# A change to a kernel

A Trainium2 kernel in Tile. Each change is traced through the code before it is run; then its result is given, and at the end why.

## The inputs

From the reference program:

~~~python
kernel_name = 'mk_prb_d2_jaxref_r8_78e25d'
~~~

The reference program's inputs, by name, type and shape:

~~~text
L0_attn_x: float32 [8, 256, 256]
L0_attn_Wq: float32 [256, 256]
L0_attn_Wk: float32 [256, 256]
L0_attn_Wv: float32 [256, 256]
L0_attn_Wo: float32 [256, 256]
L0_ffn_gate_w: float32 [8, 256]
L0_ffn_shared_wg: float32 [352, 256]
L0_ffn_shared_wu: float32 [352, 256]
L0_ffn_shared_wd: float32 [256, 352]
L0_ffn_exp_wg: float32 [8, 176, 256]
L0_ffn_exp_wu: float32 [8, 176, 256]
L0_ffn_exp_wd: float32 [8, 256, 176]
L1_attn_W_d_q: float32 [85, 256]
L1_attn_b_d_q: float32 [85]
L1_attn_q_norm_g: float32 [85]
L1_attn_q_norm_b: float32 [85]
L1_attn_W_u_q: float32 [256, 85]
L1_attn_b_u_q: float32 [256]
L1_attn_W_d_kv: float32 [136, 256]
L1_attn_b_d_kv: float32 [136]
L1_attn_kv_norm_g: float32 [128]
L1_attn_kv_norm_b: float32 [128]
L1_attn_W_u_kv: float32 [384, 128]
L1_attn_b_u_kv: float32 [384]
L1_attn_W_o: float32 [256, 256]
L1_attn_b_o: float32 [256]
L1_ffn_gate_W_packed: int32 [2048, 128]
L1_ffn_gate_scales: float32 [2048, 8]
L1_ffn_up_W_packed: int32 [2048, 128]
L1_ffn_up_scales: float32 [2048, 8]
L1_ffn_down_W_packed: int32 [256, 1024]
L1_ffn_down_scales: float32 [256, 64]
~~~

## The kernel

This version passes the check below.

~~~python
from contextlib import ExitStack
import numpy as np
import concourse.bass as bass
import concourse.tile as tile
from concourse import mybir
from concourse._compat import with_exitstack
F32 = mybir.dt.float32
F32R = mybir.dt.float32r
F16 = mybir.dt.float16
BF16 = mybir.dt.bfloat16
I32 = mybir.dt.int32
U8 = mybir.dt.uint8
FP8E5 = mybir.dt.float8e5
AF = mybir.ActivationFunctionType
ALU = mybir.AluOpType
AX = mybir.AxisListType
PSUM = bass.MemoryType.PSUM
DRAM = bass.MemoryType.DRAM
NT = 16
NB = 4
NE = 8
NSLOT = 39
EPS = 1e-5
def _emit(main, sides):
    st = [[g, n, t0, t1, 0, True] for g, n, t0, t1 in sides]
    p = 0.0
    for c in main:
        p += c
        for e in st:
            while e[5] and p >= e[2] and e[4] < e[1] * min(1.0, (p - e[2]) / (e[3] - e[2])):
                e[4] += 1
                e[5] = next(e[0], None) is not None
    for e in st:
        for _ in e[0]:
            pass
def _chain(*gens):
    for g in gens:
        yield from g
S2, S1 = 18, 13
@with_exitstack
def tile_model(ctx: ExitStack, tc: tile.TileContext, a: dict, out: bass.AP):
    nc = tc.nc
    keep = ctx.enter_context(tc.tile_pool(name="keep", bufs=1))
    work = ctx.enter_context(tc.tile_pool(name="work", bufs=2))
    psum = ctx.enter_context(tc.tile_pool(name="psum", bufs=2, space=PSUM))
    dram = ctx.enter_context(tc.tile_pool(name="dram", bufs=1, space=DRAM))
    def f(ap):
        return ap.bitcast(F32)
    def s2(name, shape=(128, 512), dt=F32):
        return work.tile(list(shape), dt, name=name, tag="s2", bufs=S2)
    def s1(name, shape=(128, 256), dt=F32):
        return work.tile(list(shape), dt, name=name, tag="s1", bufs=S1)
    def s0(name, shape, dt):
        return work.tile(list(shape), dt, name=name, tag="s0", bufs=8)
    def bank(tag, shape=(128, 512)):
        return psum.tile(list(shape), F32, name="ps" + tag, tag=tag, bufs={"A": 3, "G": 3, "Y": 2}[tag])
    def load(pool, name, dtype=F32, tag=None):
        t = pool.tile(list(a[name].shape), dtype, name=name, tag=tag or name)
        nc.sync.dma_start(out=t, in_=a[name])
        return t
    def mm3(ps, lhs, rhs, start, stop):
        nc.tensor.matmul(ps, lhsT=lhs[0], rhs=rhs[0], start=start, stop=False)
        nc.tensor.matmul(ps, lhsT=lhs[0], rhs=rhs[1], start=False, stop=False)
        nc.tensor.matmul(ps, lhsT=lhs[1], rhs=rhs[0], start=False, stop=stop)
    def split(hi, lo, src, lo_eng, hi_eng=None):
        if hi_eng is nc.vector:
            nc.vector.tensor_copy(hi, src)
        else:
            nc.scalar.copy(hi, src)
        if lo_eng is nc.gpsimd:
            nc.gpsimd.tensor_tensor(lo, src, f(hi), ALU.subtract)
        else:
            nc.vector.tensor_tensor(lo, src, f(hi), ALU.subtract)
    def center(dst, src):
        st = work.tile([128, 6], F32, name="st", tag="st", bufs=4)
        nc.vector.bn_stats(st, src)
        mv = work.tile([128, 2], F32, name="mv", tag="mv", bufs=4)
        nc.vector.bn_aggr(mv, st)
        rs = work.tile([128, 2], F32, name="rs", tag="rs", bufs=4)
        nc.gpsimd.tensor_scalar(rs[:, 0:1], mv[:, 1:2], EPS, None, ALU.add)
        nc.gpsimd.tensor_tensor(rs[:, 1:2], rs[:, 0:1], neghalf, ALU.pow)
        nc.vector.tensor_scalar(dst, src, mv[:, 0:1], rs[:, 1:2], ALU.subtract, ALU.mult)
    x_res = keep.tile([128, NT, 256], F32, name="x_res")
    xv = a["x"].rearrange("(t p) h -> p t h", p=128)
    outv = out.rearrange("(t p) h -> p t h", p=128)
    for i in range(2):
        nc.sync.dma_start(out=x_res[:, 2 * i : 2 * i + 2, :], in_=xv[:, 2 * i : 2 * i + 2, :])
    ident = load(keep, "ident")
    neghalf = keep.tile([128, 1], F32, name="neghalf")
    nc.gpsimd.memset(neghalf, -0.5)
    w12 = keep.tile([128, 2, NT], F32, name="w12")
    slot = keep.tile([128, 2, NT], I32, name="slot")
    tok = keep.tile([128, NSLOT], I32, name="tok")
    eidx = keep.tile([1, NSLOT], I32, name="eidx")
    xn_d = dram.tile([2048, 256], F32, name="xn_d")
    ys_d = dram.tile([NSLOT * 128, 256], F32, name="ys_d")
    wgu_d = dram.tile([2, 2, 128, 2, 1024], F32, name="wgu_d")
    wd_d = dram.tile([8, 128, 2, 2, 256], F32, name="wd_d")
    dq_d = dram.tile([NB, 96, 16, 512], BF16, name="dq_d")
    dk_d = dram.tile([NB, 96, 16, 512], BF16, name="dk_d")
    big = ctx.enter_context(tc.tile_pool(name="big", bufs=1))
    def region(tag, shape, dt=F32R, bufs=1):
        return big.tile(list(shape), dt, name="r" + tag, tag=tag, bufs=bufs)
    def xT_tile(tag):
        return region(tag, [128, 2, 2, 512], bufs=2)
    early = ExitStack()
    rt = early.enter_context(tc.tile_pool(name="rt", bufs=1, side="right"))
    wr1 = region("R1", [128, 4352])
    gu = [wr1[:, 1408 * x : 1408 * x + 1408].rearrange("p (k m) -> p k m", k=2) for x in range(2)]
    sd = [wr1[:, 2816 + 768 * x : 2816 + 768 * x + 768].rearrange("p (c h) -> p c h", c=3) for x in range(2)]
    gw = rt.tile([128, 2, 2, 8], F32R, name="gw")
    rw_raw = s1("raw", (128, 2, 8))
    nc.sync.dma_start(out=rw_raw, in_=a["w_rt"])
    split(gw[:, :, 0, :], gw[:, :, 1, :], rw_raw, nc.vector)
    graw = {}
    for c in range(2):
        for k in range(2):
            raw = s2("raw", (128, 352))
            nc.sync.dma_start(out=raw, in_=a["w_shgu"][:, k, 352 * c : 352 * c + 352])
            graw[k, c] = raw
    def shared_gu_split(c):
        for k in range(2):
            split(gu[0][:, k, 352 * c : 352 * c + 352], gu[1][:, k, 352 * c : 352 * c + 352], graw[k, c], nc.vector if c == 0 else nc.gpsimd)
    for b in range(1, NB):
        nc.sync.dma_start(out=x_res[:, 4 * b : 4 * b + 4, :], in_=xv[:, 4 * b : 4 * b + 4, :])
    def shared_down_weights():
        for c in range(3):
            raw = s1("raw")
            nc.sync.dma_start(out=raw, in_=a["w_shd"][:, c])
            split(sd[0][:, c], sd[1][:, c], raw, nc.gpsimd)
            yield 1
    revi = load(rt, "revi")
    first0 = load(rt, "first0")
    ut = load(rt, "ut", F16)
    iot = load(rt, "iot", F16)
    jio = load(rt, "jio", F16)
    ids = load(rt, "ids")
    jrow = load(rt, "jrow")
    ones = rt.tile([128, NE], F32, name="ones")
    nc.vector.memset(ones, 1.0)
    onesh = rt.tile([128, 128], F16, name="onesh")
    nc.vector.memset(onesh, 1.0)
    lg = rt.tile([128, NT, NE], F32, name="lg")
    eg = [region(f"G{x}", [128, 5632]) for x in range(2)]
    egv = [e.rearrange("p (e k m) -> p e k m", e=NE, k=2) for e in eg]
    ed = [region(f"D{x}", [128, 4096]) for x in range(2)]
    edv = [e.rearrange("p (e k m) -> p e k m", e=NE, k=2) for e in ed]
    def routed_weights():
        for e in range(NE):
            for k in range(2):
                raw = s2("raw", (128, 352))
                nc.sync.dma_start(out=raw, in_=a["w_egu"][:, e, k])
                split(egv[0][:, e, k], egv[1][:, e, k], raw, nc.gpsimd)
                yield 0.3
            raw = s2("raw", (88, 2, 256))
            nc.sync.dma_start(out=raw, in_=a["w_ed"][:, e])
            split(edv[0][:88, e], edv[1][:88, e], raw, nc.gpsimd)
            yield 0.3
    xT = {}
    def norm_block(b, first):
        x_ = xT_tile("XA" if not first or b < 2 else "XB")
        xT[(first, b)] = (x_[:, 0], x_[:, 1])
        tps = [bank("A"), bank("A")]
        for i in range(4):
            t = 4 * b + i
            xn = s1("xn")
            center(xn, x_res[:, t, :])
            if first:
                nc.sync.dma_start(out=xn_d[128 * t : 128 * t + 128, :], in_=xn)
            for k in range(2):
                src = xn[:, 128 * k : 128 * k + 128]
                if not first:
                    src = xn.rearrange("p (h two) -> p two h", two=2)[:, k, :]
                nc.tensor.transpose(tps[k][:, 128 * i : 128 * i + 128], src, ident)
            yield 0.22
        for k in range(2):
            split(x_[:, 0, k, :], x_[:, 1, k, :], tps[k], nc.vector)
        if first:
            yield 0.0
            lp = bank("A")
            for k in range(2):
                nc.tensor.matmul(lp[:16], lhsT=gw[:, k].rearrange("p x e -> p (x e)"), rhs=x_[:, 0, k, :], start=k == 0, stop=False)
                nc.tensor.matmul(lp[:8], lhsT=gw[:, k, 0, :], rhs=x_[:, 1, k, :], start=False, stop=k == 1)
            l16 = s2("l16", (16, 512))
            nc.scalar.copy(l16, lp[:16])
            yield 0.86
            lt = bank("A", (128, 4, 2, 8))
            for i in range(4):
                nc.tensor.transpose(lt[:, i].rearrange("p x e -> p (x e)"), l16[:, 128 * i : 128 * i + 128], ident[:16, :16])
            lo8 = s1("lo8", (128, 4, 8))
            nc.vector.tensor_copy(lo8, lt[:, :, 1, :])
            nc.vector.tensor_tensor(lg[:, 4 * b : 4 * b + 4, :], lt[:, :, 0, :], lo8, ALU.add)
            yield 0.2
    def proj(ps, w, c0, m, xt):
        for k in range(2):
            mm3(ps[:m], (w[0][:, k, c0 : c0 + m], w[1][:, k, c0 : c0 + m]), (xt[0][:, k, :], xt[1][:, k, :]), k == 0, k == 1)
    hT = {}
    def shared_up(b):
        xt = xT[(True, b)]
        hT[b] = []
        for c in range(3):
            m = 96 if c == 2 else 128
            g = bank("G")
            proj(g, gu, 128 * c, m, xt)
            sg = s2("sg")
            nc.scalar.activation(sg[:m], g[:m], AF.Silu)
            yield 1.3
            u = bank("G")
            proj(u, gu, 352 + 128 * c, m, xt)
            nc.vector.tensor_tensor(sg[:m], sg[:m], u[:m], ALU.mult)
            hh, hl = s2("hh", dt=F32R), s2("hl", dt=F32R)
            split(hh[:m], hl[:m], sg[:m], nc.gpsimd)
            hT[b].append((hh, hl))
            yield 1.3
    def shared_down(b):
        for i in range(4):
            sl = slice(128 * i, 128 * i + 128)
            yp = bank("Y")
            for c in range(3):
                m = 96 if c == 2 else 128
                mm3(yp[:, :256], [h[:m, sl] for h in hT[b][c]], [w[:m, c] for w in sd], c == 0, c == 2)
            t = 4 * b + i
            nc.vector.tensor_tensor(x_res[:, t, :], x_res[:, t, :], yp[:, :256], ALU.add)
            yield 1.0
    def routing():
        shp = [128, NT, NE]
        def T(name, dt=F32, s=shp):
            return rt.tile(s, dt, name=name)
        revb = revi.unsqueeze(1).to_broadcast(shp)
        ex = T("ex")
        nc.scalar.activation(ex, lg, AF.Exp, scale=-1.0)
        nc.vector.tensor_scalar(ex, ex, 1.0, None, ALU.add)
        sc = T("sc")
        nc.vector.reciprocal(sc, ex)
        yield 0.4
        ms, ohs = [], []
        cur = sc
        for k in range(2):
            m = T(f"m{k}", s=[128, NT])
            nc.vector.tensor_reduce(m, cur, AX.X, ALU.max)
            eq = rt.tile(shp, F32, name="eq", tag="tmp", bufs=2)
            nc.vector.tensor_tensor(eq, cur, m.unsqueeze(2).to_broadcast(shp), ALU.is_equal)
            yield 0.4
            nc.vector.tensor_tensor(eq, eq, revb, ALU.mult)
            r1 = T(f"r1{k}", s=[128, NT])
            nc.vector.tensor_reduce(r1, eq, AX.X, ALU.max)
            yield 0.4
            oh = T(f"oh{k}")
            nc.vector.tensor_tensor(oh, r1.unsqueeze(2).to_broadcast(shp), revb, ALU.is_equal)
            if k == 0:
                cur = T("s2")
                nc.vector.scalar_tensor_tensor(cur, oh, -2.0, sc, ALU.mult, ALU.add)
            ms.append(m)
            ohs.append(oh)
            yield 0.4
        pick = T("pick", F16)
        nc.vector.tensor_tensor(pick, ohs[0], ohs[1], ALU.add)
        pickf = pick.rearrange("p i e -> p (i e)")
        rank = bank("A", (128, NT, NE))
        nc.tensor.matmul(rank.rearrange("p i e -> p (i e)"), lhsT=ut, rhs=pickf, start=True, stop=True)
        cntp = bank("A", (128, NT, NE))
        nc.tensor.matmul(cntp.rearrange("p i e -> p (i e)"), lhsT=onesh, rhs=pickf, start=True, stop=True)
        wsum = T("wsum", s=[128, NT])
        nc.vector.tensor_tensor(wsum, ms[0], ms[1], ALU.add)
        nc.vector.tensor_scalar(wsum, wsum, 1e-20, None, ALU.add)
        rw = T("rw", s=[128, NT])
        nc.vector.reciprocal(rw, wsum)
        for k in range(2):
            nc.vector.scalar_tensor_tensor(w12[:, k, :], ms[k], 2.5, rw, ALU.mult, ALU.mult)
        yield 0.4
        cnt = T("cnt", s=[128, NE, NT])
        nc.vector.tensor_copy(cnt, cntp.rearrange("p i e -> p e i"))
        inc = T("inc", s=[128, NE, NT])
        nc.vector.tensor_tensor_scan(
            inc.rearrange("p e i -> p (e i)"), first0, cnt.rearrange("p e i -> p (e i)"), 0.0, ALU.mult, ALU.add
        )
        yield 0.4
        exc = T("exc", s=[128, NE, NT])
        nc.vector.tensor_tensor(exc, inc, cnt, ALU.subtract)
        nti = T("nti", I32, [128, NE])
        nc.vector.tensor_scalar(nti, inc[:, :, NT - 1], 127.0, None, ALU.add)
        nc.vector.tensor_scalar(nti, nti, 7, None, ALU.logical_shift_right)
        ntf = T("ntf", s=[128, NE])
        nc.vector.tensor_copy(ntf, nti)
        yield 0.4
        cum = T("cum", s=[128, NE])
        nc.vector.tensor_tensor_scan(cum, ones, ntf, 0.0, ALU.mult, ALU.add)
        base = T("base", s=[128, NE])
        nc.vector.tensor_tensor(base, cum, ntf, ALU.subtract)
        nc.vector.scalar_tensor_tensor(
            exc, base.unsqueeze(2).to_broadcast([128, NE, NT]), 128.0, exc, ALU.mult, ALU.add
        )
        yield 0.4
        pos = T("pos")
        nc.vector.tensor_tensor(pos, rank, exc.rearrange("p e i -> p i e"), ALU.add)
        slf = T("slf", s=[128, 2, NT])
        for k in range(2):
            pk = rt.tile(shp, F32, name="pk", tag="tmp", bufs=2)
            nc.vector.tensor_tensor(pk, pos, ohs[k], ALU.mult)
            nc.vector.tensor_reduce(slf[:, k, :], pk, AX.X, ALU.add)
            yield 0.4
        nc.vector.tensor_copy(slot, slf)
        rmi = T("rmi", I32, [128, 2, NT])
        nc.vector.tensor_scalar(rmi, slot, 127, None, ALU.bitwise_and)
        sji = T("sji", I32, [128, 2, NT])
        nc.vector.tensor_scalar(sji, slot, 7, None, ALU.logical_shift_right)
        rm = T("rm", F32, [128, 2, NT])
        nc.vector.tensor_copy(rm, rmi)
        sj = T("sj", F32, [128, 2, NT])
        nc.vector.tensor_copy(sj, sji)
        yield 0.4
        le = s2("le", (1, NSLOT, NE))
        nc.vector.tensor_tensor(
            le, cum[0:1].unsqueeze(1).to_broadcast([1, NSLOT, NE]),
            jrow[0:1].unsqueeze(2).to_broadcast([1, NSLOT, NE]), ALU.is_le,
        )
        ef = rt.tile([1, NSLOT], F32, name="ef")
        nc.vector.tensor_reduce(ef, le, AX.X, ALU.add)
        nc.vector.tensor_scalar(eidx, ef, float(NE - 1), None, ALU.min)
        yield 0.4
        tokp = bank("A", (128, NSLOT))
        for k in range(2):
            for i in range(NT):
                mo = rt.tile([128, 128], F16, name="mo", tag="mo", bufs=4)
                nc.vector.tensor_scalar(mo, iot, rm[:, k, i : i + 1], None, ALU.is_equal)
                no = rt.tile([128, NSLOT], F16, name="no", tag="no", bufs=4)
                nc.vector.tensor_scalar(no, jio, sj[:, k, i : i + 1], ids[:, i : i + 1], ALU.is_equal, ALU.mult)
                nc.tensor.matmul(tokp, lhsT=mo, rhs=no, start=k == 0 and i == 0, stop=k == 1 and i == NT - 1)
                yield 0.2
        nc.vector.tensor_copy(tok, tokp)
        yield 0.1
    def dequant(pname, sname, i, dst, direct=False):
        pk = s2("pk", dt=I32)
        nc.sync.dma_start(out=pk, in_=a[pname][:, i])
        sb = s2("sb")
        nc.sync.dma_start(out=sb, in_=a[sname][:, i])
        p8 = s0("p8", (128, 512), U8)
        nc.vector.tensor_copy(p8, pk.bitcast(U8).rearrange("p (n b) -> p n b", b=4)[:, :, 0])
        p32 = p8.bitcast(I32)
        yield 0.3
        for par in range(2):
            c1 = s0("c1", (128, 128), I32)
            c2 = s0("c2", (128, 128), I32)
            if par == 0:
                nc.vector.tensor_scalar(c1, p32, 1, 0x0E0E0E0E, ALU.logical_shift_left, ALU.bitwise_and)
                nc.vector.tensor_scalar(c2, p32, 4, -0x7F7F7F80, ALU.logical_shift_left, ALU.bitwise_and)
            else:
                nc.vector.tensor_scalar(c1, p32, 3, 0x0E0E0E0E, ALU.logical_shift_right, ALU.bitwise_and)
                nc.vector.tensor_scalar(c2, p32, -0x7F7F7F80, None, ALU.bitwise_and)
            nc.vector.tensor_tensor(c1, c1, c2, ALU.bitwise_or)
            w = s2("wdq")
            nc.vector.scalar_tensor_tensor(w, c1.bitcast(FP8E5), 16384.0, sb, ALU.mult, ALU.mult)
            yield 0.5
            if direct:
                split(dst(0, par), dst(1, par), w, nc.gpsimd)
                yield 0.5
                continue
            wh, wl = s2("wh", dt=F32R), s2("wl", dt=F32R)
            split(wh, wl, w, nc.gpsimd)
            for x, t in ((0, wh), (1, wl)):
                d, tv = dst(x, par), f(t)
                if len(d.shape) == 3:
                    tv = tv.rearrange("p (c h) -> p c h", h=256)
                nc.sync.dma_start(out=d, in_=tv)
            yield 0.5
    def dequant_d(i):
        return dequant(
            "down_p", "down_s", i, lambda x, par: wd_d[2 * i : 2 * i + 2, :, x, par, :].rearrange("c p h -> p c h")
        )
    def dequant_gu(m, i):
        n = ("gate", "up")[m]
        if i < 2:
            return dequant(n + "_p", n + "_s", i, lambda x, par: wgu_d[m, x, :, par, 512 * i : 512 * i + 512])
        return dequant(
            n + "_p", n + "_s", i, lambda x, par: wgu[m][x][:, par, 512 * i : 512 * i + 512], True
        )
    def moe():
        st = {}
        def gather(j):
            xg = s1("xg")
            nc.gpsimd.indirect_dma_start(
                out=xg, out_offset=None, in_=xn_d[:, :],
                in_offset=bass.IndirectOffsetOnAxis(ap=tok[:, j : j + 1], axis=0),
            )
            st[j] = {"xg": xg}
        def xpose(j):
            tp = bank("A", (128, 256))
            for k in range(2):
                nc.tensor.transpose(tp[:, 128 * k : 128 * k + 128], st[j]["xg"][:, 128 * k : 128 * k + 128], ident)
            gh, gl = s1("gh", dt=F32R), s1("gl", dt=F32R)
            split(gh, gl, tp, nc.vector)
            st[j]["g"] = (gh, gl)
        def up(j):
            ev = nc.tensor.value_load(eidx[0:1, j : j + 1], min_val=0, max_val=NE - 1)
            st[j]["ev"] = ev
            gp = bank("G", (128, 352))
            for k in range(2):
                mm3(
                    gp, [g[:, 128 * k : 128 * k + 128] for g in st[j]["g"]],
                    [w[:, bass.ds(ev, 1), k, :] for w in egv], k == 0, k == 1,
                )
            h = s1("h", (128, 176))
            nc.scalar.activation(h, gp[:, 0:176], AF.Silu)
            nc.vector.tensor_tensor(h, h, gp[:, 176:352], ALU.mult)
            st[j]["h"] = h
        def hpose(j):
            hp = bank("A", (128, 256))
            for k in range(2):
                nc.tensor.transpose(hp[:88, 128 * k : 128 * k + 128], st[j]["h"][:, 88 * k : 88 * k + 88], ident)
            hh, hl = s1("hh", dt=F32R), s1("hl", dt=F32R)
            split(hh[:88], hl[:88], hp[:88], nc.vector)
            st[j]["hT"] = (hh, hl)
        def down(j):
            ev = st[j]["ev"]
            yp = bank("Y", (128, 256))
            for k in range(2):
                mm3(
                    yp, [h[:88, 128 * k : 128 * k + 128] for h in st[j]["hT"]],
                    [w[:88, bass.ds(ev, 1), k, :] for w in edv], k == 0, k == 1,
                )
            ys = s1("ys")
            nc.scalar.copy(ys, yp)
            nc.sync.dma_start(out=ys_d[128 * j : 128 * j + 128, :], in_=ys)
            del st[j]
        for j in range(3):
            gather(j)
        xpose(0)
        for j in range(NSLOT + 1):
            if j < NSLOT:
                up(j)
                yield 0.95
            if j + 3 < NSLOT:
                gather(j + 3)
            if j + 1 < NSLOT:
                xpose(j + 1)
            if j > 0:
                down(j - 1)
            yield 0.86
            if j < NSLOT:
                hpose(j)
            yield 0.22
    def attn_weights():
        w = region("R1", [128, 4096])
        at = [w[:, 2048 * x : 2048 * x + 2048].rearrange("p (m k e) -> p m k e", m=4, k=2) for x in range(2)]
        for m in range(4):
            raw = s2("raw", (128, 2, 256))
            nc.sync.dma_start(out=raw, in_=a["w_att"][:, m])
            split(at[0][:, m], at[1][:, m], raw, nc.gpsimd)
        return at
    def combine(t):
        for k in range(2):
            yg = s1("yg")
            nc.gpsimd.indirect_dma_start(
                out=yg, out_offset=None, in_=ys_d[:, :],
                in_offset=bass.IndirectOffsetOnAxis(ap=slot[:, k, t : t + 1], axis=0),
            )
            nc.vector.scalar_tensor_tensor(
                x_res[:, t, :], yg, w12[:, k, t : t + 1], x_res[:, t, :], ALU.mult, ALU.add
            )
    def lin_attn(at, one):
        vT = {}
        def out_proj(b):
            for i in range(4):
                sl = slice(128 * i, 128 * i + 128)
                yp = bank("Y", (128, 256))
                for ec in range(2):
                    mm3(yp, [v[:, sl] for v in vT[b][ec]], [w[:, 3, ec, :] for w in at], ec == 0, ec == 1)
                t = 4 * b + i
                nc.vector.tensor_tensor(x_res[:, t, :], x_res[:, t, :], yp, ALU.add)
                yield 0.65
        for b in range(NB):
            vT[b] = []
            for ec in range(2):
                combine(4 * b + 2 * ec)
                ps = [None] * 3
                for m in (1, 2, 0):
                    ps[m] = bank("G")
                    proj(ps[m], [w[:, m] for w in at], 128 * ec, 128, xT[(True, b)])
                    if m == 1:
                        kv = s2("kv")
                        nc.scalar.copy(kv, ps[1])
                    elif m == 2:
                        nc.vector.tensor_tensor(kv, kv, ps[2], ALU.mult)
                        cs = s2("cs")
                        for s in range(2):
                            sl = slice(256 * s, 256 * s + 256)
                            nc.vector.tensor_tensor_scan(cs[:, sl], one.to_broadcast([128, 256]), kv[:, sl], 0.0, ALU.mult, ALU.add)
                    else:
                        nc.vector.scalar_tensor_tensor(cs, cs, 0.0625, ps[0], ALU.mult, ALU.mult)
                        vh, vl = s2("vh", dt=F32R), s2("vl", dt=F32R)
                        split(vh, vl, cs, nc.gpsimd)
                        vT[b].append((vh, vl))
                    yield 1.3
                combine(4 * b + 2 * ec + 1)
                if ec == 0 and b > 0:
                    yield from out_proj(b - 1)
        yield from out_proj(NB - 1)
    for _ in norm_block(0, True):
        pass
    shared_gu_split(0)
    shared_gu_split(1)
    _emit(
        _chain(
            shared_up(0), shared_up(1), shared_down(0), shared_up(2), shared_down(1),
            shared_up(3), shared_down(2), shared_down(3),
        ),
        [
            (_chain(*[norm_block(b, True) for b in range(1, NB)]), 21, 0.5, 9.0),
            (shared_down_weights(), 3, 6.0, 12.0),
            (routing(), 49, 10.0, 36.0),
            (routed_weights(), 24, 4.0, 46.0),
        ],
    )
    early.close()
    at = attn_weights()
    one = keep.tile([128, 1], F32, name="one")
    nc.gpsimd.memset(one, 1.0)
    _emit(moe(), [(_chain(*[dequant_gu(m, i) for i in range(2) for m in range(2)], dequant_d(0)), 25, 2.0, 76.0)])
    late = ctx.enter_context(tc.tile_pool(name="late", bufs=1, side="right"))
    v_aug = late.tile([128, 4, 16, 32], F32, name="v_aug")
    nc.gpsimd.memset(v_aug, 0.0)
    nc.gpsimd.memset(v_aug[:, :, :, 16:17], 1.0)
    wgu = []
    wdc = []
    def ffn_weights():
        for m, tg in ((0, "G"), (1, "D")):
            pair = []
            for x in range(2):
                t = region(f"{tg}{x}", [128, 5632 if m == 0 else 4096])
                v = t[:, 0:4096].rearrange("p (k n) -> p k n", k=2)
                nc.sync.dma_start(out=f(v[:, :, 0:1024]), in_=wgu_d[m, x])
                pair.append(v)
                if m == 0:
                    wdc.append(t[:, 4096:5120].rearrange("p (x q h) -> p x q h", x=2, q=2))
            wgu.append(pair)
    done = [0] * NT
    def finish(t):
        done[t] += 1
        if done[t] == 2:
            nc.sync.dma_start(out=outv[:, t, :], in_=x_res[:, t, :])
    def ffn():
        pend = []
        yps = {}
        def down(b, ci, ih, il):
            w = wdc[(ci // 2) % 2]
            for i in range(4):
                sl = slice(128 * i, 128 * i + 128)
                o = yps[b][i // 2][:, i % 2, :]
                r = [w[:, x, ci % 2, :] for x in range(2)]
                nc.tensor.matmul(o, lhsT=ih[:, sl], rhs=r[0], start=ci == 0 and i % 2 == 0, stop=False)
                nc.tensor.matmul(o, lhsT=ih[:, sl], rhs=r[1], start=False, stop=False)
                nc.tensor.matmul(o, lhsT=il[:, sl], rhs=r[0], start=False, stop=ci == 15 and i % 2 == 1)
                yield 0.33
            if ci == 15:
                for i in range(4):
                    t = 4 * b + i
                    nc.vector.tensor_tensor(x_res[:, t, :], x_res[:, t, :], yps[b][i // 2][:, i % 2, :], ALU.add)
                    finish(t)
        for b in range(NB):
            xt = xT[(False, b)]
            for ci in range(16):
                if ci == 2:
                    yps[b] = [bank("Y", (128, 2, 256)) for _ in range(2)]
                if ci % 2 == 0:
                    nc.sync.dma_start(out=f(wdc[(ci // 2) % 2]), in_=wd_d[ci // 2])
                g = bank("G")
                for k in range(2):
                    cs = slice(128 * ci, 128 * ci + 128)
                    mm3(g, [w[:, k, cs] for w in wgu[0]], (xt[0][:, k, :], xt[1][:, k, :]), k == 0, k == 1)
                    yield 0.65
                gc, g2 = s2("gc"), s2("g2")
                nc.scalar.copy(gc, g)
                nc.scalar.activation(g2, g, AF.Square)
                nc.vector.scalar_tensor_tensor(g2, g2, 1.0 / 0.044715, gc, ALU.add, ALU.mult)
                nc.scalar.activation(g2, g2, AF.Tanh, scale=0.7978845608028654 * 0.044715)
                u = bank("G")
                for k in range(2):
                    mm3(u, [w[:, k, cs] for w in wgu[1]], (xt[0][:, k, :], xt[1][:, k, :]), k == 0, k == 1)
                    yield 0.65
                nc.vector.scalar_tensor_tensor(g2, g2, 1.0, gc, ALU.add, ALU.mult)
                nc.vector.scalar_tensor_tensor(gc, g2, 0.5, u, ALU.mult, ALU.mult)
                ih, il = s2("ih", dt=F32R), s2("il", dt=F32R)
                split(ih, il, gc, nc.gpsimd)
                pend.append((b, ci, ih, il))
                if len(pend) > 2:
                    yield from down(*pend.pop(0))
        for p in pend:
            yield from down(*p)
    lw = {}
    def attn1_weights():
        w = region("R1", [128, 3328])
        wdn = [w[:, 512 * x : 512 * x + 512].rearrange("p (k m) -> p k m", k=2) for x in range(2)]
        wuk = [w[:, 1024 + 384 * x : 1024 + 384 * x + 384] for x in range(2)]
        wo1 = [w[:, 1792 + 512 * x : 1792 + 512 * x + 512].rearrange("p (k m) -> p k m", k=2) for x in range(2)]
        wq = w[:85, 2816:3328].rearrange("p (x c m) -> p x c m", x=2, c=2)
        for name, ws in (("w_dn", wdn), ("w_ukv", wuk), ("w_o1", wo1)):
            sh = list(a[name].shape)
            raw = s2("raw", [sh[0], sh[1] * sh[2]])
            rv = raw.rearrange("p (k m) -> p k m", k=sh[1]) if sh[1] > 1 else raw
            nc.sync.dma_start(out=rv, in_=a[name] if sh[1] > 1 else a[name][:, 0])
            split(ws[0], ws[1], rv, nc.gpsimd)
        for n in ("bdn", "bvo", "lnp", "bqk", "csb", "cmask"):
            lw[n] = load(late, n)
        uq, csw = s2("uq", (85, 3, 128)), s2("csw", (85, 3, 128))
        nc.sync.dma_start(out=uq, in_=a["w_uq"])
        nc.sync.dma_start(out=csw, in_=a["csw"])
        nc.vector.tensor_tensor(uq, uq, csw, ALU.mult)
        nc.vector.tensor_tensor(uq[:, 1, :], uq[:, 1, :], uq[:, 2, :], ALU.add)
        split(wq[:, 0], wq[:, 1], uq[:, 0:2, :], nc.gpsimd)
        bq4 = late.tile([128, 2], F32, name="bq4")
        bqk, csb = lw["bqk"], lw["csb"]
        nc.vector.tensor_scalar(bq4[:, 0:1], bqk[:, 0:1], 0.25, None, ALU.mult)
        nc.vector.tensor_scalar(bq4[:, 1:2], bqk[:, 1:2], csb[:, 0:1], None, ALU.mult)
        nc.vector.scalar_tensor_tensor(bq4[:, 1:2], bqk[:, 2:3], csb[:, 1:2], bq4[:, 1:2], ALU.mult, ALU.add)
        lw.update(wdn=wdn, wuk=wuk, wo1=wo1, wuq=[wq[:, x] for x in range(2)], bq4=bq4)
        lw["aug"] = []
        for i in range(2):
            ag = region("XB", [128, 2, 8, 256], BF16, bufs=2)
            nc.vector.memset(ag[96:98, 1], 1.0)
            lw["aug"].append(ag)
    def split3(src, p):
        pcs = [s1(f"pc{i}", (128, 512), BF16) for i in range(3)]
        r = s2("r3")
        nc.vector.tensor_copy(pcs[0][:p], src)
        nc.vector.tensor_tensor(r[:p], src, pcs[0][:p], ALU.subtract)
        nc.scalar.copy(pcs[1][:p], r[:p])
        nc.gpsimd.tensor_tensor(pcs[2][:p], r[:p], pcs[1][:p], ALU.subtract)
        return pcs
    QS = ((0, 1, 2), (3, 4), (5,))
    KS = ((0, 3, 5), (1, 4), (2,))
    kvl = {}
    def latents(b):
        xt = xT[(False, b)]
        wdn, wuk, wuq = lw["wdn"], lw["wuk"], lw["wuq"]
        tq, tk = None, None
        cns = []
        def tr(i):
            sl = slice(128 * i, 128 * i + 128)
            nc.tensor.transpose(tq[:104, sl], cns[i][:, 0:104], ident)
            nc.tensor.transpose(tk[:, sl], cns[i][:, 128:256], ident)
        tq, tk = bank("A"), bank("A")
        for i in range(4):
            ps = bank("A", (128, 256))
            sl = slice(128 * i, 128 * i + 128)
            for k in range(2):
                mm3(ps, [x[:, k, sl] for x in xt], [w[:, k, :] for w in wdn], k == 0, k == 1)
            c = s1("c")
            nc.vector.tensor_tensor(c, ps, lw["bdn"], ALU.add)
            cn = s1("cn")
            nc.gpsimd.memset(cn[:, 85:96], 0.0)
            center(cn[:, 0:85], c[:, 0:85])
            center(cn[:, 128:256], c[:, 96:224])
            nc.vector.tensor_copy(cn[:, 96:104], c[:, 224:232])
            cns.append(cn)
            yield 0.65
            if i > 0:
                tr(i - 1)
                yield 0.22
        yield 0.0
        tr(3)
        krT = s2("krT", (8, 512))
        nc.vector.tensor_copy(krT, tq[96:104, :])
        lat = []
        lnp = lw["lnp"]
        for j, (p, src) in enumerate(((85, tq), (128, tk))):
            cl = s2("cl")
            nc.scalar.activation(cl[:p], src[:p], AF.Identity, scale=lnp[:p, 2 * j : 2 * j + 1], bias=lnp[:p, 2 * j + 1 : 2 * j + 2])
            ch, c2 = s2("ch", dt=F32R), s2("c2", dt=F32R)
            split(ch[:p], c2[:p], cl[:p], nc.vector)
            lat.append((ch[:p], c2[:p]))
        yield 0.22
        def send(dst, pcs, slots, half, bc):
            for pc, ss in zip(pcs, slots):
                for s0 in ss:
                    d = dst[b, 16 * s0 + half : 16 * s0 + half + 8]
                    if bc:
                        nc.sync.dma_start(out=d, in_=pc[:8].unsqueeze(1).to_broadcast([8, 16, 512]))
                    else:
                        nc.sync.dma_start(out=d.rearrange("d h t -> (d h) t"), in_=pc)
        send(dk_d, split3(krT, 8), KS, 8, True)
        for w, l, bias, dst, sl, half in (
            ([w[:, 0, :] for w in wuq], lat[0], lw["bq4"][:, 0:1], dq_d, QS, 0),
            ([w[:, 1, :] for w in wuq], lat[0], lw["bq4"][:, 1:2], dq_d, QS, 8),
            ([w[:, 0:128] for w in wuk], lat[1], lw["bqk"][:, 3:4], dk_d, KS, 0),
        ):
            ps = bank("A")
            mm3(ps, w, l, True, True)
            qa = s2("qa")
            nc.scalar.activation(qa, ps, AF.Identity, bias=bias)
            send(dst, split3(qa, 128), sl, half, False)
            yield 0.65
        kvl[b] = lat[1]
    def values(q):
        b = q // 2
        for i in range(2):
            ps = bank("A", (128, 256))
            o = 256 * (q % 2) + 128 * i
            mm3(ps, [x[:, o : o + 128] for x in kvl[b]], [w[:, 128:384] for w in lw["wuk"]], True, True)
            nc.vector.tensor_tensor(
                v_aug[:, 2 * (q % 2) + i, :, 0:16], ps.rearrange("p (h d) -> p h d", d=16),
                lw["bvo"][:, 0].rearrange("p (h d) -> p h d", d=16), ALU.add,
            )
            yield 1
    yT = {}
    def scores_max(n):
        b, s, hf = n // 4, n // 2 % 2, n % 2
        cmask = lw["cmask"]
        qg, kg = lw["aug"][n % 2][:, 0], lw["aug"][n % 2][:, 1]
        hs = slice(8 * hf, 8 * hf + 8)
        ts = slice(256 * s, 256 * s + 256)
        nc.sync.dma_start(out=qg[0:96], in_=dq_d[b, :, hs, ts])
        nc.sync.dma_start(out=kg[0:96], in_=dk_d[b, :, hs, ts])
        mq = work.tile([128, 2, 8], F32, name="mq", tag="mq", bufs=2)
        for _ in range(3):
            yield 1
        for qt in (1, 0):
            nk = 256 if qt else 128
            per = 512 // nk
            for h0 in range(0, 8, per):
                ps = bank("A")
                for h in range(h0, h0 + per):
                    nc.tensor.matmul(
                        ps[:, (h - h0) * nk : (h - h0 + 1) * nk],
                        lhsT=qg[0:96, h, 128 * qt : 128 * qt + 128], rhs=kg[0:96, h, 0:nk], start=True, stop=True,
                    )
                for h in range(h0, h0 + per):
                    junk = s0("junk", (128, 256), BF16)
                    nc.vector.tensor_tensor_reduce(
                        junk[:, :nk], ps[:, (h - h0) * nk : (h - h0 + 1) * nk], cmask[:, 256 - nk :],
                        1.0, -1e30, ALU.add, ALU.max, mq[:, qt, h : h + 1],
                    )
                yield 1
        yield 1
        mt = bank("A", (128, 256))
        for qt in range(2):
            nc.tensor.transpose(mt[:8, 128 * qt : 128 * qt + 128], mq[:, qt, :], ident)
        nmh, nml = s0("nmh", (8, 256), BF16), s0("nml", (8, 256), BF16)
        nc.scalar.activation(nmh, mt[:8], AF.Copy, scale=-1.0)
        nc.vector.scalar_tensor_tensor(nml, mt[:8], -1.0, nmh, ALU.mult, ALU.subtract)
        nc.sync.dma_start(out=qg[96:97], in_=nmh)
        nc.sync.dma_start(out=qg[97:98], in_=nml)
        yield 1
    def probs_values(n):
        b, s, hf = n // 4, n // 2 % 2, n % 2
        qg, kg = lw["aug"][n % 2][:, 0], lw["aug"][n % 2][:, 1]
        ysb = {}
        def keep_causal(p, m):
            nc.gpsimd.affine_select(p, p, [[0, m], [1, 128]], ALU.is_ge, 0.0, base=0, channel_multiplier=-1)
        def pv(g, pts, p1):
            o = bank("A", (128, 256))
            for x in range(4):
                h = 8 * hf + 4 * g + x
                nc.tensor.matmul(o[32 * x : 32 * x + 32, :], lhsT=v_aug[:, 2 * s, h, :], rhs=pts[x // 2][:, x % 2, :], start=True, stop=False)
            for x in range(4):
                h = 8 * hf + 4 * g + x
                nc.tensor.matmul(o[32 * x : 32 * x + 32, 128:256], lhsT=v_aug[:, 2 * s + 1, h, :], rhs=p1[:, x, :], start=False, stop=True)
            ysb[g] = s1("ysb")
            nc.scalar.copy(ysb[g], o)
        pend = None
        for g in range(2):
            pts = []
            for hp in range(2):
                ps = bank("A")
                for x in range(2):
                    h = 4 * g + 2 * hp + x
                    nc.tensor.matmul(ps[:, 256 * x : 256 * x + 256], lhsT=kg[0:98, h, 0:128], rhs=qg[0:98, h, :], start=True, stop=True)
                pt = s2("pt", (128, 2, 256))
                nc.scalar.activation(pt.rearrange("p x q -> p (x q)"), ps, AF.Exp)
                keep_causal(pt[:, :, 0:128], 2)
                pts.append(pt)
                yield 1
            ps = bank("A")
            for x in range(4):
                h = 4 * g + x
                nc.tensor.matmul(ps[:, 128 * x : 128 * x + 128], lhsT=kg[0:98, h, 128:256], rhs=qg[0:98, h, 128:256], start=True, stop=True)
            p1 = s2("p1", (128, 4, 128))
            nc.scalar.activation(p1.rearrange("p x q -> p (x q)"), ps, AF.Exp)
            keep_causal(p1, 4)
            yield 1
            if pend:
                pv(*pend)
                yield 1
            pend = (g, pts, p1)
        yield 1
        pv(*pend)
        yield 1
        yns = []
        for qt in range(2):
            yt = bank("A", (128, 256))
            for g in range(2):
                nc.tensor.transpose(yt[:, 128 * g : 128 * g + 128], ysb[g][:, 128 * qt : 128 * qt + 128], ident)
            ytv = yt.rearrange("p (h c) -> p h c", c=32)
            rz = work.tile([128, 8], F32, name="rz", tag="rz", bufs=2)
            nc.vector.reciprocal(rz, ytv[:, :, 16])
            yn = s0("yn", (128, 128), F32)
            nc.vector.tensor_tensor(
                yn.rearrange("p (h d) -> p h d", d=16), ytv[:, :, 0:16],
                rz.unsqueeze(2).to_broadcast([128, 8, 16]), ALU.mult,
            )
            yns.append(yn)
            yield 1
        tp = bank("A", (128, 256))
        for qt in range(2):
            nc.tensor.transpose(tp[:, 128 * qt : 128 * qt + 128], yns[qt], ident)
        yh, yl = s1("yh", dt=F32R), s1("yl", dt=F32R)
        split(yh, yl, tp, nc.vector)
        yT[n] = (yh, yl)
        yield 1
        if hf == 1:
            yield 1
            for qt in range(2):
                po = bank("A", (128, 256))
                sl = slice(128 * qt, 128 * qt + 128)
                for k in range(2):
                    mm3(po, [y[:, sl] for y in yT[n - 1 + k]], [w[:, k, :] for w in lw["wo1"]], k == 0, k == 1)
                t = 4 * b + 2 * s + qt
                nc.vector.tensor_tensor(x_res[:, t, :], x_res[:, t, :], po, ALU.add)
                nc.gpsimd.tensor_tensor(x_res[:, t, :], x_res[:, t, :], lw["bvo"][:, 1], ALU.add)
                finish(t)
                yield 1
    for _ in lin_attn(at, one):
        pass
    ffn_weights()
    for _ in norm_block(0, False):
        pass
    attn1_weights()
    CH = 3.92
    sides = []
    def side(g, n, t0, t1):
        sides.append((t0, (g, n, CH * t0, CH * t1)))
    side(latents(0), 14, 0.2, 4.0)
    for n in range(16):
        o = 3.4 * n
        side(scores_max(n), 12, 4.5 + o, 7.4 + o)
        side(probs_values(n), 15 if n % 2 else 12, 8.2 + o, 11.2 + o)
    for q in range(8):
        side(values(q), 2, 6.8 * q + 1.4 + 3.0, 6.8 * q + 7.0)
    for b in range(1, NB):
        side(norm_block(b, False), 5, 13.6 * b - 6.0, 13.6 * b - 2.0)
        side(latents(b), 14, 13.6 * b - 2.0, 13.6 * b + 3.6)
    side(dequant_d(1), 5, 0.2, 2.5)
    side(_chain(dequant_gu(0, 2), dequant_gu(1, 2)), 10, 2.5, 7.0)
    side(dequant_d(2), 5, 5.0, 7.0)
    side(_chain(dequant_gu(0, 3), dequant_gu(1, 3)), 10, 7.0, 11.0)
    side(dequant_d(3), 5, 9.0, 11.0)
    _emit(ffn(), [s for _, s in sorted(sides, key=lambda z: z[0])])
def layout(i):
    f4 = np.float32
    o = {}
    g = {k: np.asarray(v) for k, v in i.items()}
    o["x"] = g["L0_attn_x"].reshape(2048, 256)
    def kp(wt):
        return wt.reshape(2, 128, -1).transpose(1, 0, 2)
    o["w_shgu"] = kp(np.concatenate([g["L0_ffn_shared_wg"].T, g["L0_ffn_shared_wu"].T], 1))
    o["w_rt"] = kp(g["L0_ffn_gate_w"].T)
    sd = np.zeros((384, 256), f4)
    sd[:352] = g["L0_ffn_shared_wd"].T
    o["w_shd"] = sd.reshape(3, 128, 256).transpose(1, 0, 2)
    o["w_att"] = np.stack([kp(g["L0_attn_" + n].T) for n in ("Wq", "Wk", "Wv", "Wo")], 1)
    egu = np.concatenate([g["L0_ffn_exp_wg"], g["L0_ffn_exp_wu"]], 1)
    o["w_egu"] = egu.transpose(2, 0, 1).reshape(2, 128, 8, 352).transpose(1, 2, 0, 3)
    o["w_ed"] = g["L0_ffn_exp_wd"].transpose(2, 0, 1).reshape(2, 88, 8, 256).transpose(1, 2, 0, 3)
    o["ident"] = np.eye(128, dtype=f4)
    o["revi"] = np.broadcast_to(8 - np.arange(8, dtype=f4), (128, 8))
    fi = np.ones((128, 8, 16), f4)
    fi[:, :, 0] = 0
    o["first0"] = fi.reshape(128, 128)
    o["ut"] = np.triu(np.ones((128, 128)), 1).astype(np.float16)
    o["iot"] = np.broadcast_to(np.arange(128), (128, 128)).astype(np.float16)
    o["jio"] = np.broadcast_to(np.arange(NSLOT), (128, NSLOT)).astype(np.float16)
    o["ids"] = (np.arange(16)[None, :] * 128 + np.arange(128)[:, None]).astype(f4)
    o["jrow"] = np.arange(NSLOT, dtype=f4)[None, :]
    def kr(wt):
        return wt.reshape(128, 2, -1)
    wq, wkv = g["L1_attn_W_d_q"].T, g["L1_attn_W_d_kv"].T
    z = np.zeros
    o["w_dn"] = kr(np.concatenate([wq, z((256, 11), f4), wkv, z((256, 24), f4)], 1))
    bd = np.concatenate([g["L1_attn_b_d_q"], z(11, f4), g["L1_attn_b_d_kv"], z(24, f4)])
    o["bdn"] = np.broadcast_to(bd, (128, 256))
    uq = g["L1_attn_W_u_q"].reshape(16, 16, 85)
    bq = g["L1_attn_b_u_q"].reshape(16, 16)
    sw = (np.arange(8) + 4) % 8 + 8
    sel = [np.arange(8), np.arange(8, 16), sw]
    o["w_uq"] = np.stack([uq[:, d].transpose(2, 1, 0).reshape(85, 128) for d in sel], 1)
    ukv = g["L1_attn_W_u_kv"].reshape(16, 24, 128)
    bkv = g["L1_attn_b_u_kv"].reshape(16, 24)
    o["w_ukv"] = np.concatenate(
        [ukv[:, :8].transpose(2, 1, 0).reshape(128, 128), ukv[:, 8:].reshape(256, 128).T], 1
    )[:, None, :]
    o["w_o1"] = kp(g["L1_attn_W_o"].T)
    o["bqk"] = np.stack([bq[:, d].T.reshape(128) for d in sel] + [bkv[:, :8].T.reshape(128)], 1)
    o["bvo"] = np.broadcast_to(np.stack([bkv[:, 8:].reshape(256), g["L1_attn_b_o"]]), (128, 2, 256))
    lnp = z((128, 4), f4)
    lnp[:85, 0] = g["L1_attn_q_norm_g"]
    lnp[:85, 1] = g["L1_attn_q_norm_b"]
    lnp[:, 2] = g["L1_attn_kv_norm_g"]
    lnp[:, 3] = g["L1_attn_kv_norm_b"]
    o["lnp"] = lnp
    inv = (f4(1.0) / f4(10000.0)) ** (np.arange(0, 8, 2, dtype=f4) / f4(8))
    fr = np.arange(16, dtype=f4)[:, None] * inv[None, :]
    cos, sin = np.cos(fr).astype(f4) * f4(0.25), np.sin(fr).astype(f4) * f4(0.25)
    c8 = np.concatenate([cos, cos], 1).T.reshape(128)
    s8 = np.concatenate([sin, -sin], 1).T.reshape(128)
    o["csb"] = np.stack([c8, s8], 1)
    o["csw"] = np.broadcast_to(np.stack([np.full(128, 0.25, f4), c8, s8]), (85, 3, 128))
    m = z((128, 256), f4)
    m[:, 128:] = np.where(np.arange(128)[None, :] > np.arange(128)[:, None], f4(-1e30), f4(0))
    o["cmask"] = m
    for n in ("gate", "up"):
        p = g[f"L1_ffn_{n}_W_packed"].reshape(8, 128, 2, 128)
        o[n + "_p"] = p.transpose(3, 0, 2, 1).reshape(128, 4, 512)
        sc = g[f"L1_ffn_{n}_scales"].reshape(8, 128, 2, 8)
        o[n + "_s"] = np.repeat(sc.transpose(3, 0, 2, 1).reshape(8, 4, 512), 16, 0)
    o["down_p"] = g["L1_ffn_down_W_packed"].T.reshape(8, 128, 256).transpose(1, 0, 2).reshape(128, 4, 512)
    o["down_s"] = np.repeat(
        g["L1_ffn_down_scales"].T.reshape(8, 8, 256).transpose(1, 0, 2).reshape(8, 4, 512), 16, 0
    )
    return {k: np.ascontiguousarray(v) for k, v in o.items()}
def kernel(**inputs):
    import concourse.bacc as _bacc
    import concourse.tile as _tile
    from concourse.bass_utils import run_bass_kernel_spmd as _run
    nc = _bacc.Bacc("TRN2", target_bir_lowering=False, num_devices=1)
    lay = layout(inputs)
    arrays, aps = {}, {}
    for name, arr in lay.items():
        arrays[f"in_{name}"] = arr
        aps[name] = nc.dram_tensor(f"in_{name}", arr.shape, mybir.dt.from_np(arr.dtype), kind="ExternalInput").ap()
    out = nc.dram_tensor("out_0", (2048, 256), F32, kind="ExternalOutput").ap()
    with _tile.TileContext(nc) as tc:
        tile_model(tc, aps, out)
    r = _run(nc, [arrays], core_ids=[0])
    return r.results[0]["out_0"].reshape(8, 256, 256)
~~~

## The check

Each version is built for the chip and then run in the instruction-level simulator with its race detector on. The run must end, and the outputs must be finite and agree with the reference within bounds. A version can fail by a data race, a semaphore race, a deadlock, NaN or inf, wrong values, a read of memory that it has not written, or a refusal by the build. The simulator fills memory that was never written with NaN and refuses most reads of bytes that still belong to an earlier tile. Tile gives a tile its slot at its first write; tiles of one tag take their slots in the order in which the code first writes them, while other ready work may be reordered; a deadlock over slots is found when the kernel is built.

## Change 1, to the kernel above

~~~diff
--- before.py
+++ after.py
@@ -21,15 +21,23 @@
 NE = 8
 NSLOT = 39
 EPS = 1e-5
+LAG = 1.0
 def _emit(main, sides):
     st = [[g, n, t0, t1, 0, True] for g, n, t0, t1 in sides]
     p = 0.0
+    def due(e):
+        return e[2] + (e[3] - e[2]) * (e[4] + 0.5) / e[1]
     for c in main:
         p += c
-        for e in st:
-            while e[5] and p >= e[2] and e[4] < e[1] * min(1.0, (p - e[2]) / (e[3] - e[2])):
-                e[4] += 1
-                e[5] = next(e[0], None) is not None
+        lag = 0.0
+        while True:
+            ready = [e for e in st if e[5] and due(e) <= p - lag]
+            if not ready:
+                break
+            e = min(ready, key=due)
+            e[4] += 1
+            e[5] = next(e[0], None) is not None
+            lag = LAG
     for e in st:
         for _ in e[0]:
             pass
@@ -160,19 +168,25 @@
     def norm_block(b, first):
         x_ = xT_tile("XA" if not first or b < 2 else "XB")
         xT[(first, b)] = (x_[:, 0], x_[:, 1])
-        tps = [bank("A"), bank("A")]
+        xns = []
         for i in range(4):
             t = 4 * b + i
             xn = s1("xn")
             center(xn, x_res[:, t, :])
             if first:
                 nc.sync.dma_start(out=xn_d[128 * t : 128 * t + 128, :], in_=xn)
-            for k in range(2):
-                src = xn[:, 128 * k : 128 * k + 128]
+            xns.append(xn)
+            yield 0.0
+        yield 0.0
+        tps = []
+        for k in range(2):
+            tps.append(bank("A"))
+            for i in range(4):
+                src = xns[i][:, 128 * k : 128 * k + 128]
                 if not first:
-                    src = xn.rearrange("p (h two) -> p two h", two=2)[:, k, :]
+                    src = xns[i].rearrange("p (h two) -> p two h", two=2)[:, k, :]
                 nc.tensor.transpose(tps[k][:, 128 * i : 128 * i + 128], src, ident)
-            yield 0.22
+        yield 0.88
         for k in range(2):
             split(x_[:, 0, k, :], x_[:, 1, k, :], tps[k], nc.vector)
         if first:
@@ -505,7 +519,7 @@
             shared_up(3), shared_down(2), shared_down(3),
         ),
         [
-            (_chain(*[norm_block(b, True) for b in range(1, NB)]), 21, 0.5, 9.0),
+            (_chain(*[norm_block(b, True) for b in range(1, NB)]), 28, 0.5, 9.0),
             (shared_down_weights(), 3, 6.0, 12.0),
             (routing(), 49, 10.0, 36.0),
             (routed_weights(), 24, 4.0, 46.0),
@@ -632,13 +646,7 @@
     def latents(b):
         xt = xT[(False, b)]
         wdn, wuk, wuq = lw["wdn"], lw["wuk"], lw["wuq"]
-        tq, tk = None, None
         cns = []
-        def tr(i):
-            sl = slice(128 * i, 128 * i + 128)
-            nc.tensor.transpose(tq[:104, sl], cns[i][:, 0:104], ident)
-            nc.tensor.transpose(tk[:, sl], cns[i][:, 128:256], ident)
-        tq, tk = bank("A"), bank("A")
         for i in range(4):
             ps = bank("A", (128, 256))
             sl = slice(128 * i, 128 * i + 128)
@@ -646,18 +654,23 @@
                 mm3(ps, [x[:, k, sl] for x in xt], [w[:, k, :] for w in wdn], k == 0, k == 1)
             c = s1("c")
             nc.vector.tensor_tensor(c, ps, lw["bdn"], ALU.add)
+            yield 0.65
             cn = s1("cn")
             nc.gpsimd.memset(cn[:, 85:96], 0.0)
             center(cn[:, 0:85], c[:, 0:85])
             center(cn[:, 128:256], c[:, 96:224])
             nc.vector.tensor_copy(cn[:, 96:104], c[:, 224:232])
             cns.append(cn)
-            yield 0.65
-            if i > 0:
-                tr(i - 1)
-                yield 0.22
+            yield 0.0
         yield 0.0
-        tr(3)
+        tq = bank("A")
+        for i in range(4):
+            nc.tensor.transpose(tq[:104, 128 * i : 128 * i + 128], cns[i][:, 0:104], ident)
+        yield 0.44
+        tk = bank("A")
+        for i in range(4):
+            nc.tensor.transpose(tk[:, 128 * i : 128 * i + 128], cns[i][:, 128:256], ident)
+        yield 0.44
         krT = s2("krT", (8, 512))
         nc.vector.tensor_copy(krT, tq[96:104, :])
         lat = []
@@ -828,7 +841,7 @@
     sides = []
     def side(g, n, t0, t1):
         sides.append((t0, (g, n, CH * t0, CH * t1)))
-    side(latents(0), 14, 0.2, 4.0)
+    side(latents(0), 16, 0.2, 4.0)
     for n in range(16):
         o = 3.4 * n
         side(scores_max(n), 12, 4.5 + o, 7.4 + o)
@@ -836,8 +849,8 @@
     for q in range(8):
         side(values(q), 2, 6.8 * q + 1.4 + 3.0, 6.8 * q + 7.0)
     for b in range(1, NB):
-        side(norm_block(b, False), 5, 13.6 * b - 6.0, 13.6 * b - 2.0)
-        side(latents(b), 14, 13.6 * b - 2.0, 13.6 * b + 3.6)
+        side(norm_block(b, False), 7, 13.6 * b - 6.0, 13.6 * b - 2.0)
+        side(latents(b), 16, 13.6 * b - 2.0, 13.6 * b + 3.6)
     side(dequant_d(1), 5, 0.2, 2.5)
     side(_chain(dequant_gu(0, 2), dequant_gu(1, 2)), 10, 2.5, 7.0)
     side(dequant_d(2), 5, 5.0, 7.0)
~~~

### Trace

**Step 1. Hunks.**
- `_emit`: each side step gets a due point. At each main yield the earliest due step goes first, and further steps only if they are 1.0 overdue. The cap at `n` is gone.
- `norm_block`: four `xn` (tag s1) are kept. Both `tps` banks (tag A) are written after them, across one yield.
- First `_emit`: count 21 becomes 28.
- `latents`: `tr` is gone. `c` lives over a yield, four `cn` are kept, and `tq` then `tk` (tag A) are first written late.
- `side` counts: `latents` 14 to 16, `norm_block` 5 to 7.

**Step 2. Counts.** `norm_block` with `first` yields 4+1+1+1+1+1 = 9, so three make 27 and the end makes 28. Without `first` it yields 6, and the splits fall in the 7th segment. `latents` yields 8+1+2+1+3 = 15, and `kvl[b] = lat[1]` sits in the 16th. Without the cap a low count cannot strand a segment. `e[5]` still stops an exhausted generator.

**Step 3. First phase: does each `xT` exist and hold data before its read?** The block 1 split is index 6, due 0.5+8.5*6.5/28 = 2.47. `shared_up(1)` starts at p = 7.8. The block 3 write of `lg` is index 26, due 8.54. The first routing step is due 10.27, and `shared_up(2)` starts at 19.6. Every write is traced before its reader: `min(ready, key=due)` keeps due order among the side steps, and at each main yield every side step that is 1.0 overdue is run before `main` goes on.

**Step 4. FFN phase, in units of CH = 3.92.** One block costs 16*2.6 + 64*0.33 = 62.72, or 16 units.
- `norm_block(b)` splits at 13.6b-2.29. `latents(b)` starts at 13.6b-1.83, and FFN block b starts near 16b. Order holds for b = 1, 2, 3.
- `kvl[b]` is set at 13.6b+3.43. `values(2b)` starts at 13.6b+5.05, so there is no KeyError. For b = 0 it is 3.88 against 5.05.
- `scores_max(4b)` starts at 13.6b+4.62, after every `send`, so `dq_d` and `dk_d` are written.
- `scores_max(n)` writes `nmh` at index 10, 7.04+3.4n. `probs_values(n)` starts at 8.32+3.4n.
- `scores_max(n)` overwrites `aug[n%2]` at 4.62+3.4n. `probs_values(n-2)` last reads it at 1.4+3.4n+1.38.
- `values(q)` ends before 6.8q+7. `probs_values(2q)` starts after 6.8q+8.2. The previous user of those `v_aug` slots is done by about 6.8q+1.

**Step 5. Can the lag of 1.0 carry a weight write past its reader?** Chunk ci starts at p = 5.2+3.92(ci-2): 13.04 for 4, 28.72 for 8, 44.4 for 12. A step due at p-1 or less is certainly out.
- `dequant_d(1)` last due is 2.27*3.92 = 8.9, against 12.04.
- `dequant_d(2)` last due is 26.7, against 27.72.
- `dequant_d(3)` last due is 42.3, against 43.4.
- The `dequant_gu` chains are last due at 26.6 and 42.3, against the same bounds.

The margins are about 1, and each closes. In the `moe` phase any remainder is flushed by `for _ in e[0]` before `ffn_weights`.

**Step 6. Tag A, three banks.** `norm_block` holds two across `yield 0.88`. `latents` holds `tq`, then `tk`, across two yields. What may come between (`scores_max`, `probs_values`, `values`) takes one bank and empties it inside its own segment, so the peak is 3. `norm_block(b)` releases at 13.6b-2.29, before `latents(b)` starts, and `latents(b-1)` ended near 13.6b-10. In the first phase `rank`, `cntp` and `tokp` come after 10, when the norms are done. `lp` is first written after both splits. No cycle over banks.

**Step 7. Tag s1, 13 slots.** `norm_block` holds 4 `xn`. `probs_values` holds at most 4 (`yT[n-1]` and `ysb`, later `yh`/`yl`). `latents` holds 4 `cn` plus `c`. The peak is about 9. The three `split3` pieces come after the `cn` are released.

**Step 8. Tag s2, 18 slots: does the later timing raise the peak?** Near p = 39.16 in chunk 10, `p5` of `probs_values(0)` (due 37.53) goes first, then the steps due by 38.16, index 6 of the gate/up chain and index 1 of `dequant_d(3)` among them. Held: 6 softmax tiles, 2+2 for the dequants, 2 in `kvl[0]`, making 12. Then `ih`, `il` are written beside `gc` and two pending pairs, which is 7. The sum is 19 against 18.

**Step 9. Is that a deadlock?** `il` of chunk 10 must wait for a release. The pair of chunk 8 is released by `down(0, 8, ...)`. Its matmuls need `ih`/`il` of chunk 8, already written, `yps[0]`, which has its banks, and a loaded `wdc`. None needs a new s2 tile. They are traced later but ready, and ready work may be reordered past the blocked write. The `pv` of group 0 is likewise free to run. So a release exists that does not depend on `il`. How the builder picks is not printed, so this is the residual risk.

**Step 10. Contents of the moved operands.** Transposes read `xns[i]` with the same slices, and the `two=2` de-interleave is kept. Each writes its own 128 columns of a bank. As the Trainium skill's PSUM page states, several transposes packed in one bank are safe because nothing accumulates. `cn[:, 0:104]` is covered by 0:85, 85:96 and 96:104, and 128:256 by the second `center`. `tq[96:104]` was written by the `[:104]` transposes. `c` is read after the yield under its own local name. Engines, shapes and dtypes are unchanged.

**Step 11. Races.** No manual semaphore exists. Tile derives its waits from traced order, and steps 3 to 5 show that the producers checked there are still traced before their consumers. `x_res` of block b is read by `center` before any FFN or attention add to it.

**Step 12. Weighing.** Values and trace order hold. The riskiest new point is the s2 pressure of steps 8 and 9, closed by the ready `nc.tensor.matmul(o, lhsT=il[:, sl], ...)` of the older pair. Next come the weight margins of about 1 in step 5. The forecast is a pass, with a slot deadlock as the main alternative.

Verdict before the run: it passes the check (chance of passing: 77 in 100).

### Result

The version passed the check.

## Why change 1 passed

A near version read memory that it had not written, or went out of bounds:

~~~text
RuntimeError: Attempt to read data for sbuf tensor lg_124 (id: 29) accessed memory that's partially uninitialized
~~~

From that version to this one:

~~~diff
--- before.py
+++ after.py
@@ -520,5 +520,5 @@
         ),
         [
-            (_chain(*[norm_block(b, True) for b in range(1, NB)]), 21, 0.5, 9.0),
+            (_chain(*[norm_block(b, True) for b in range(1, NB)]), 28, 0.5, 9.0),
             (shared_down_weights(), 3, 6.0, 12.0),
             (routing(), 49, 10.0, 36.0),
@@ -842,5 +842,5 @@
     def side(g, n, t0, t1):
         sides.append((t0, (g, n, CH * t0, CH * t1)))
-    side(latents(0), 14, 0.2, 4.0)
+    side(latents(0), 16, 0.2, 4.0)
     for n in range(16):
         o = 3.4 * n
@@ -850,6 +850,6 @@
         side(values(q), 2, 6.8 * q + 1.4 + 3.0, 6.8 * q + 7.0)
     for b in range(1, NB):
-        side(norm_block(b, False), 5, 13.6 * b - 6.0, 13.6 * b - 2.0)
-        side(latents(b), 14, 13.6 * b - 2.0, 13.6 * b + 3.6)
+        side(norm_block(b, False), 7, 13.6 * b - 6.0, 13.6 * b - 2.0)
+        side(latents(b), 16, 13.6 * b - 2.0, 13.6 * b + 3.6)
     side(dequant_d(1), 5, 0.2, 2.5)
     side(_chain(dequant_gu(0, 2), dequant_gu(1, 2)), 10, 2.5, 7.0)
~~~

The easiest break is the order in which `_emit` traces side steps. It now runs them by `due`, which divides by the declared count `e[1]`. A generator with more segments than its count therefore runs late. `norm_block(b, True)` now has 9 yields, so three blocks give 28 segments. Block 3 writes its part of `lg` at index 26.

With 28, that step is due at 0.5 + 8.5*26.5/28 = 8.54. Routing step 0, `nc.scalar.activation(ex, lg, AF.Exp, scale=-1.0)`, is due at 10.27, and `min(ready, key=due)` keeps that order.

With 21, the write is due at 11.23, after routing. The Exp is then traced while a quarter of `lg` is unwritten. The near version's message names exactly that: `lg_124` "partially uninitialized". Tile orders accesses by traced order, so it cannot supply a write traced later. The rule comes from the code and the message.

The near version also kept 5 for `norm_block(b, False)`. That puts the split at 13.6b-0.8, after `latents(b)` starts at 13.6b-1.8, so `latents` would read an unwritten `x_` (not run: the build or run stopped on `lg`). The count 7 puts the split at 13.6b-2.29, ahead of 13.6b-1.83.

On a chip. No chip run of this version is shown, and a pass in the simulator leaves that open.

The trace in hindsight. The forecast was right. Step 3 decided it, with 8.54 against 10.27 on the `lg` write; step 2 supplied the counts 28, 7 and 16, and step 4 closed the second place, -2.29 against -1.83.

Step 5 is false in "The margins are about 1": for `dequant_d(1)` it is 12.04 - 8.9 = 3.1. The other four are between 1.0 and 1.2. The conclusion is unaffected.

Step 9 rested on a guess about the builder's slot choice. The pass settles that the s2 pressure of step 8, 19 tiles in traced order against 18 slots, does not deadlock this build. It also settles the tag A banks for this build. It does not confirm the figure of 19 itself.

To carry over. When a change adds yields to a generator paced by a declared count, recount its segments and compare the due point of each write with that of its first reader in the other generators. Tile derives its data dependencies from the traced order.
